# Split-precision (hi/lo float32r) first expert matmul with ScalarE, GpSimd and VectorE preparing the pieces; attention normalisation shortened and PE order in the attention loop rearranged

A Trainium2 kernel in raw Bass, reviewed for correctness before it was run.

## The reference

~~~python
import numpy as np
import jax
import jax.numpy as jnp
def _softmax(x, axis=-1):
    return jax.nn.softmax(x, axis=axis)
def _gelu(x):
    return jax.nn.gelu(x, approximate=True)
def _silu(x):
    return jax.nn.silu(x)
def _sigmoid(x):
    return jax.nn.sigmoid(x)
def _layernorm(x, axis=-1, eps=1e-05):
    m = jnp.mean(x, axis=axis, keepdims=True)
    v = jnp.var(x, axis=axis, keepdims=True)
    return (x - m) / jnp.sqrt(v + eps)
def _scatter_add(tgt, idx, src, axis=0):
    return tgt.at[idx].add(src)
def _segment_sum(src, seg, n):
    return jax.ops.segment_sum(src, seg, n)
kernel_name = 'mk_seq_postln_d1_jaxref_r8_cdbf9e'
def setup_inputs(seed: int=0):
    np.random.seed(seed)
    _w = jnp.asarray
    def _L0_attn_setup():
        import jax, jax.numpy as jnp
        import numpy as np
        N_HEADS = 16
        HEAD_DIM = 64
        DIM = 128
        BATCH = 2
        SEQ = 256
        key = jax.random.key(seed)
        ks = jax.random.split(key, 6)
        hd = N_HEADS * HEAD_DIM
        scale_in = 1.0 / np.sqrt(DIM)
        scale_out = 1.0 / np.sqrt(hd)
        return {'x': jax.random.normal(ks[0], (BATCH, SEQ, DIM), dtype=jnp.float32), 'Wq': jax.random.normal(ks[1], (DIM, hd), dtype=jnp.float32) * scale_in, 'Wk': jax.random.normal(ks[2], (DIM, hd), dtype=jnp.float32) * scale_in, 'Wv': jax.random.normal(ks[3], (DIM, hd), dtype=jnp.float32) * scale_in, 'Wo': jax.random.normal(ks[4], (hd, DIM), dtype=jnp.float32) * scale_out, 'bo': jnp.zeros((DIM,), dtype=jnp.float32)}
    _L0_attn_in = _L0_attn_setup()
    def _L0_ffn_setup():
        import jax, jax.numpy as jnp
        import numpy as np
        TOP_K = 2
        key = jax.random.key(seed)
        k1, k2, k3, k4 = jax.random.split(key, 4)
        B, S, H, F, E = (2, 256, 128, 352, 8)
        hidden_states = jax.random.normal(k1, (B, S, H), dtype=jnp.float32)
        wqkv = jax.random.normal(k2, (3 * E, H), dtype=jnp.float32) * 0.02
        w1 = jax.random.normal(k3, (E, 2 * F, H), dtype=jnp.float32) * 0.02
        w2 = jax.random.normal(k4, (E, H, F), dtype=jnp.float32) * 0.02
        return {'hidden_states': hidden_states, 'wqkv': wqkv, 'w1': w1, 'w2': w2}
    _L0_ffn_in = _L0_ffn_setup()
    _d = {'L0_attn_x': _L0_attn_in['x'], 'L0_attn_Wq': _L0_attn_in['Wq'], 'L0_attn_Wk': _L0_attn_in['Wk'], 'L0_attn_Wv': _L0_attn_in['Wv'], 'L0_attn_Wo': _L0_attn_in['Wo'], 'L0_attn_bo': _L0_attn_in['bo'], 'L0_ffn_wqkv': _L0_ffn_in['wqkv'], 'L0_ffn_w1': _L0_ffn_in['w1'], 'L0_ffn_w2': _L0_ffn_in['w2']}
    _x0 = _d['L0_attn_x']
    _d['L0_attn_x'] = jax.random.normal(jax.random.fold_in(jax.random.key(seed), 1), (2, 1024, 128), dtype=_x0.dtype)
    del _x0
    return _d
def reference(L0_attn_x, L0_attn_Wq, L0_attn_Wk, L0_attn_Wv, L0_attn_Wo, L0_attn_bo, L0_ffn_wqkv, L0_ffn_w1, L0_ffn_w2):
    def _L0_attn_ref(x, Wq, Wk, Wv, Wo, bo):
        import jax, jax.numpy as jnp
        import numpy as np
        N_HEADS = 16
        HEAD_DIM = 64
        DIM = 128
        BATCH = 2
        SEQ = 256
        b, s, _ = x.shape
        q = (x @ Wq).reshape(b, s, N_HEADS, HEAD_DIM)
        k = (x @ Wk).reshape(b, s, N_HEADS, HEAD_DIM)
        v = (x @ Wv).reshape(b, s, N_HEADS, HEAD_DIM)
        dot = jnp.einsum('bihd,bkhd->bhik', q, k)
        w = jax.nn.softmax(dot / jnp.sqrt(jnp.float32(HEAD_DIM)), axis=-1)
        a = jnp.einsum('bhij,bjhd->bihd', w, v)
        a = a.reshape(b, s, N_HEADS * HEAD_DIM)
        return a @ Wo + bo
    def _L0_ffn_ref(hidden_states, wqkv, w1, w2):
        import jax, jax.numpy as jnp
        import numpy as np
        TOP_K = 2
        b, s, h = hidden_states.shape
        E = w1.shape[0]
        mixed = hidden_states @ wqkv.T
        q, k, v = jnp.split(mixed, 3, axis=-1)
        q = q.astype(jnp.float32)
        k = k.astype(jnp.float32)
        v = v.astype(jnp.float32)
        attn = jax.nn.softmax(q[..., :, None] * k[..., None, :], axis=-1)
        logits = jnp.einsum('bsej,bsj->bse', attn, v).reshape(-1, E)
        top_logits, idx = jax.lax.top_k(logits, TOP_K)
        scores = jax.nn.softmax(top_logits.astype(jnp.float32), axis=-1).astype(hidden_states.dtype)
        N = b * s
        x = hidden_states.reshape(N, h)
        token_ids = jnp.repeat(jnp.arange(N), TOP_K)
        expert_ids = idx.reshape(-1)
        x_rep = x[token_ids]
        out = jnp.zeros_like(x_rep)
        for e in range(E):
            h1 = x_rep @ w1[e].T
            a, g = jnp.split(h1, 2, axis=-1)
            he = jax.nn.silu(a) * g @ w2[e].T
            out = out + jnp.where((expert_ids == e)[:, None], he, jnp.zeros((), out.dtype))
        out = out * scores.reshape(-1, 1)
        combined = out.reshape(N, TOP_K, h).sum(axis=1)
        return combined.reshape(b, s, h)
    x = L0_attn_x
    x = _layernorm(x + _L0_attn_ref(x, L0_attn_Wq, L0_attn_Wk, L0_attn_Wv, L0_attn_Wo, L0_attn_bo), axis=-1)
    x = _layernorm(x + _L0_ffn_ref(x, L0_ffn_wqkv, L0_ffn_w1, L0_ffn_w2), axis=-1)
    return x
_drawn_inputs = setup_inputs
def setup_inputs(seed=0):
    import zlib
    import numpy as np
    out = dict(_drawn_inputs(seed))
    spreads = {'L0_attn_bo': (0.0, 0.1)}
    factors = {'L0_ffn_wqkv': 8.0, 'L0_ffn_w1': 8.0, 'L0_ffn_w2': 8.0}
    for name, (base, spread) in spreads.items():
        noise = np.random.default_rng([zlib.crc32(name.encode()), seed]).standard_normal(out[name].shape)
        drawn = base * np.exp(spread * noise) if base else spread * noise
        out[name] = jnp.asarray(drawn.astype(out[name].dtype))
    for name, factor in factors.items():
        out[name] = (out[name] * factor).astype(out[name].dtype)
    return out
~~~

## The kernel before

This version passed the check below.

~~~python
from contextlib import ExitStack
import concourse.bass as bass
from concourse import mybir
ALU = mybir.AluOpType
ACT = mybir.ActivationFunctionType
AX = mybir.AxisListType
F32 = mybir.dt.float32
F32R = mybir.dt.float32r
F16 = mybir.dt.float16
P = 128
B, S, D = 2, 1024, 128
H, HD = 16, 64
E, F = 8, 352
T = B * S // P
TB = S // P
PAIRS = B * H // 2
VW = 2 * HD + 1
EPS = 1e-5
SCALE = HD ** -0.5
EXP_BIAS = 4.0
V_TOP = 32768.0
POOL_COLS = 832
CH = 8
PCH = 2 * CH
LEAD_S = 3
LEAD_M = 14
PRO_MISC = 9
MISC = 10
F_CHUNKS = [(0, 128), (128, 128), (256, 96)]
def load_and_values(nc, io, mem):
    with ExitStack() as ctx:
        sb = lambda name, shape, dt: ctx.enter_context(nc.sbuf_tensor(name, shape, dt))
        sem = lambda name: ctx.enter_context(nc.semaphore(name))
        xT = sb("xT", [P, T * P], F32)
        wv = sb("wv", [P, H * HD], F32)
        bo = sb("bo", [P, D], F32)
        tops = sb("tops", [P, 2], F32)
        alltops = sb("alltops", [P, 2], F32)
        bound = sb("bound", [P, 2], F32)
        vt = sb("vt", [P, 2, H, VW], F16)
        vps = ctx.enter_context(nc.psum_tensor("vps", [P, 2, 2, 512], F32))
        s_x, s_xT, s_wv, s_bo = sem("s_x"), sem("s_xT"), sem("s_wv"), sem("s_bo")
        s_top, s_alltop, s_bound = sem("s_top"), sem("s_alltop"), sem("s_bound")
        s_zero, s_ident = sem("s_zero"), sem("s_ident")
        s_ones = sem("s_ones")
        s_vps, s_vhi, s_vlo = sem("s_vps"), sem("s_vhi"), sem("s_vlo")
        s_vout = [sem("s_vout0"), sem("s_vout1")]
        block = ctx.enter_context(nc.Block())
        @block.sync
        def _(sp):
            sp.dma_start(xT[:], io["xT"]).then_inc(s_xT, 16)
            sp.dma_start(wv[:], io["Wv"]).then_inc(s_wv, 16)
            sp.dma_start(mem["y"][:], io["x"].rearrange("b (t p) d -> p (b t) d", p=P)).then_inc(s_x, 16)
            sp.dma_start(bo[:], io["bo"].rearrange("(a d) -> a d", a=1).broadcast_to([P, D])).then_inc(s_bo, 16)
            for t in range(T):
                sp.wait_ge(s_vhi, 2 * t + 2)
                sp.wait_ge(s_vlo, 2 * t + 2)
                b, i = divmod(t, TB)
                dst = io["v_dram"][b * H // 2:(b + 1) * H // 2, :, i, :].rearrange("j p c -> p j c")
                sp.dma_start(dst, vt[:, t % 2].rearrange("p (j a) c -> p j (a c)", a=2)).then_inc(s_vout[t % 2], 16)
            for k in range(2):
                sp.wait_ge(s_vout[k], 16 * T // 2)
        @block.gpsimd
        def _(pool):
            nc.gpsimd.memset(mem["ident"][:], 0.0).then_inc(s_zero, 1)
            pool.wait_ge(s_zero, 1)
            nc.gpsimd.affine_select(out=mem["ident"][:], in_=mem["ident"][:], compare_op=ALU.not_equal, fill=1.0,
                                    base=0, pattern=[[-1, P]], channel_multiplier=1).then_inc(s_ident, 1)
            pool.wait_ge(s_top, 2)
            nc.gpsimd.partition_all_reduce(alltops[:], tops[:], P, bass.bass_isa.ReduceOp.max).then_inc(s_alltop, 1)
            pool.wait_ge(s_ident, 1)
        @block.vector
        def _(dve):
            nc.vector.memset(vt[:, :, :, HD:HD + 1], 1.0).then_inc(s_ones, 1)
            dve.wait_ge(s_xT, 16)
            nc.vector.tensor_reduce(tops[:, 0:1], xT[:], AX.X, ALU.max, apply_absolute_value=True).then_inc(s_top, 1)
            dve.wait_ge(s_wv, 16)
            nc.vector.tensor_reduce(tops[:, 1:2], wv[:], AX.X, ALU.max, apply_absolute_value=True).then_inc(s_top, 1)
            dve.wait_ge(s_alltop, 1)
            nc.vector.scalar_tensor_tensor(out=bound[:, 0:1], in0=alltops[:, 0:1], scalar=D / V_TOP,
                                           in1=alltops[:, 1:2], op0=ALU.mult, op1=ALU.mult).then_inc(s_bound, 1)
            dve.wait_ge(s_bound, 1)
            nc.vector.tensor_scalar(mem["vinv"][:], bound[:, 0:1], 1e-30, None, ALU.max).then_inc(s_bound, 1)
            dve.wait_ge(s_bound, 2)
            nc.vector.reciprocal(mem["vscale"][:], mem["vinv"][:]).then_inc(s_bound, 1)
            dve.wait_ge(s_x, 16)
            dve.wait_ge(s_bo, 16)
            nc.vector.tensor_tensor(mem["y"][:], mem["y"][:], bo[:].unsqueeze(1).broadcast_to([P, T, D]), ALU.add)
            dve.wait_ge(s_bound, 3)
            for t in range(T):
                for h in range(2):
                    dve.wait_ge(s_vhi, 2 * t + h + 1)
                    part = vt[:, t % 2, h * H // 2:(h + 1) * H // 2, :]
                    nc.vector.scalar_tensor_tensor(
                        out=part[:, :, HD + 1:VW], in0=vps[:, t % 2, h, :].rearrange("p (h c) -> p h c", c=HD),
                        scalar=mem["vscale"][:, 0:1], in1=part[:, :, 0:HD],
                        op0=ALU.mult, op1=ALU.subtract).then_inc(s_vlo, 1)
            dve.wait_ge(s_ones, 1)
        @block.scalar
        def _(act):
            act.wait_ge(s_bound, 3)
            act.wait_ge(s_ones, 1)
            for t in range(T):
                if t >= 2:
                    act.wait_ge(s_vout[t % 2], 16 * (t // 2))
                for h in range(2):
                    act.wait_ge(s_vps, 2 * t + h + 1)
                    part = vt[:, t % 2, h * H // 2:(h + 1) * H // 2, :]
                    nc.scalar.activation(part[:, :, 0:HD], vps[:, t % 2, h, :].rearrange("p (h c) -> p h c", c=HD),
                                         ACT.Copy, scale=mem["vscale"][:, 0:1]).then_inc(s_vhi, 1)
        @block.tensor
        def _(pe):
            pe.wait_ge(s_xT, 16)
            pe.wait_ge(s_wv, 16)
            for t in range(T):
                for h in range(2):
                    if t >= 2:
                        pe.wait_ge(s_vlo, 2 * (t - 2) + h + 1)
                    nc.tensor.matmul(vps[:, t % 2, h, :], xT[:, t * P:(t + 1) * P], wv[:, h * 512:(h + 1) * 512],
                                     start=True, stop=True).then_inc(s_vps, 1)
def attention(nc, io, mem):
    with ExitStack() as ctx:
        sb = lambda name, shape, dt: ctx.enter_context(nc.sbuf_tensor(name, shape, dt))
        sem = lambda name: ctx.enter_context(nc.semaphore(name))
        wqk = sb("wqk", [P, 2, P], F32)
        xTb = sb("xTb", [P, S], F32)
        hi = sb("hi", [P, 2, S], F32R)
        lo = sb("lo", [P, 2, S], F32R)
        q_hh = sb("q_hh", [P, 2, 2, S], F32R)
        q_lm = sb("q_lm", [P, 2, 2, S], F32R)
        k_hl = sb("k_hl", [P, 2, 2, S], F32R)
        k_h1 = sb("k_h1", [P, 2, 2, S], F32R)
        vbuf = sb("vbuf", [P, 2, TB, 2, VW], F16)
        mx = sb("mx", [P, 2, TB], F32)
        negm = sb("negm", [TB, 2, P], F32R)
        p32 = sb("p32", [P, 4, 1024], F32)
        ph = sb("ph", [P, 4, 1024], F16)
        pl = sb("pl", [P, 4, 1024], F16)
        rec = sb("rec", [P, 2, 4], F32)
        aoT = sb("aoT", [P, 4, P], F32)
        sps = ctx.enter_context(nc.psum_tensor("sps", [P, 2, 1024], F32))
        mps = ctx.enter_context(nc.psum_tensor("mps", [P, 1024], F32))
        ops = ctx.enter_context(nc.psum_tensor("ops", [P, 512], F32))
        misc = ctx.enter_context(nc.psum_tensor("misc", [P, 512], F32))
        O = ops[:, 0:4 * (HD + 1)].rearrange("p (q c) -> p q c", c=HD + 1)
        s_w, s_v, s_wo, s_negm = sem("s_w"), sem("s_v"), sem("s_wo"), sem("s_negm")
        s_head = [sem("s_head0"), sem("s_head1")]
        s_scores, s_maxmm, s_misc, s_pv = sem("s_scores"), sem("s_maxmm"), sem("s_misc"), sem("s_pv")
        s_exp, s_hi = sem("s_exp"), sem("s_hi")
        s_mx, s_subv, s_used, s_oevac = sem("s_mx"), sem("s_subv"), sem("s_used"), sem("s_oevac")
        s_rec, s_init, s_subp = sem("s_rec"), sem("s_init"), sem("s_subp")
        block = ctx.enter_context(nc.Block())
        @block.sync
        def _(sp):
            def ready(x):
                return sp.snap(sp.to_reg(x))
            def load_projection(pair_of_batch, token):
                column = pair_of_batch * P
                sp.dma_start(wqk[:, 0, :], io["Wq"][:, bass.ds(column, P)]).then_inc(s_w, 16)
                sp.dma_start(wqk[:, 1, :], io["Wk"][:, bass.ds(column, P)]).then_inc(s_w, 16)
                sp.dma_start(xTb[:], io["xT"][:, bass.ds(token, S)]).then_inc(s_w, 16)
            def load_values(pair, par):
                sp.dma_start(vbuf[:, par], io["v_dram"][bass.ds(pair, 1), :, :, :].rearrange(
                    "o p t (a c) -> p (o t) a c", a=2)).then_inc(s_v, 16)
            def spread_head(par, a):
                r = slice(HD * a, HD * a + HD)
                for dst, src in ((q_hh[0:HD, par, a, :], hi[r, 0, :]), (q_hh[HD:P, par, a, :], hi[r, 0, :]),
                                 (q_lm[0:HD, par, a, :], lo[r, 0, :]), (k_hl[0:HD, par, a, :], hi[r, 1, :]),
                                 (k_hl[HD:P, par, a, :], lo[r, 1, :]), (k_h1[0:HD, par, a, :], hi[r, 1, :])):
                    sp.dma_start(dst.bitcast(F32), src.bitcast(F32)).then_inc(s_head[a], 16)
            sp.dma_start(mem["wo"][:, 1, :], io["Wo"][0:P, :]).then_inc(s_wo, 16)
            load_projection(0, 0)
            load_values(0, 0)
            sp.wait_ge(s_used, 4)
            spread_head(0, 0)
            spread_head(0, 1)
            load_projection(1, 0)
            sp.wait_ge(s_used, 8)
            for a in range(2):
                sp.wait_ge(s_head[a], 96)
                spread_head(1, a)
            with sp.Fori(0, PAIRS // 2) as it:
                for par in range(2):
                    pp = it * 2 + par
                    next_pair = ready((pp + 1) % PAIRS)
                    wo_row = ready(pp % (H // 2) * P)
                    pair_of_batch = ready((pp + 2) % (H // 2))
                    token = ready((pp + 2) % PAIRS // (H // 2) * S)
                    values_loaded = ready(16 * pp + 16)
                    values_used = ready(PCH * pp + LEAD_S + 1)
                    wo_loaded = ready(16 * pp + 16)
                    wo_used = ready(MISC * pp + 4)
                    projected = ready(MISC * pp + 8)
                    pair_split = ready(PRO_MISC + MISC * pp + 9)
                    head_scored = [ready(PCH * pp + CH), ready(PCH * pp + PCH)]
                    head_spread = ready(96 * pp + 192)
                    sp.wait_ge(s_v, values_loaded)
                    sp.wait_ge(s_scores, values_used)
                    load_values(next_pair, 1 - par)
                    sp.wait_ge(s_misc, wo_used)
                    sp.wait_ge(s_wo, wo_loaded)
                    sp.dma_start(mem["wo"][:, par, :], io["Wo"][bass.ds(wo_row, P), :]).then_inc(s_wo, 16)
                    sp.wait_ge(s_misc, projected)
                    load_projection(pair_of_batch, token)
                    sp.wait_ge(s_used, pair_split)
                    sp.wait_ge(s_scores, head_scored[0])
                    sp.wait_ge(s_head[0], head_spread)
                    spread_head(par, 0)
                    sp.wait_ge(s_scores, head_scored[1])
                    sp.wait_ge(s_head[1], head_spread)
                    spread_head(par, 1)
            for a in range(2):
                sp.wait_ge(s_head[a], 96 * (PAIRS + 2))
            sp.wait_ge(s_v, 16 * (PAIRS + 1))
            sp.wait_ge(s_w, 48 * (PAIRS + 2))
            sp.wait_ge(s_wo, 16 * PAIRS + 16)
        @block.tensor
        def _(pe):
            def scores(par, a, c, n, first_of_head):
                half, kk = divmod(c, CH // 2)
                q = slice(half * 512, half * 512 + 512)
                if first_of_head is not None:
                    pair, head = first_of_head
                    pe.wait_ge(s_head[a], 96 * pair + 96)
                    pe.wait_ge(s_negm, 16 * head + 16)
                buf = c % 2
                if n is not None:
                    pe.wait_ge(s_exp, n - 1)
                for kt in range(2):
                    k = slice((2 * kk + kt) * P, (2 * kk + kt + 1) * P)
                    out = sps[:, buf, kt * 512:(kt + 1) * 512]
                    nc.tensor.matmul(out, k_hl[:, par, a, k], q_hh[:, par, a, q], start=True, stop=False)
                    mm = nc.tensor.matmul(out, k_h1[0:HD + 1, par, a, k], q_lm[0:HD + 1, par, a, q],
                                          start=False, stop=True)
                mm.then_inc(s_scores, 1)
            def maxima(par, a, qt, item, pair=None):
                if pair is not None:
                    pe.wait_ge(s_head[a], 96 * pair + 96)
                if item is not None:
                    pe.wait_ge(s_mx, item)
                for kh in range(2):
                    mm = nc.tensor.matmul(mps[:, kh * 512:(kh + 1) * 512], q_hh[:, par, a, qt * P:(qt + 1) * P],
                                          k_hl[:, par, a, kh * 512:(kh + 1) * 512], start=True, stop=True)
                mm.then_inc(s_maxmm, 1)
            def project(k, job, loads):
                if k == 0:
                    pe.wait_ge(s_w, loads)
                pe.wait_ge(s_used, job)
                nc.tensor.matmul(misc[:], wqk[:, k // 2, :], xTb[:, k % 2 * 512:(k % 2 + 1) * 512],
                                 start=True, stop=True).then_inc(s_misc, 1)
            def turn_maxima(a, job, items):
                pe.wait_ge(s_mx, items)
                pe.wait_ge(s_used, job)
                nc.tensor.transpose(misc[0:TB, 0:P], mx[:, a, :], mem["ident"][:]).then_inc(s_misc, 1)
            def turn_output(par, half, job, units):
                pe.wait_ge(s_oevac, units)
                pe.wait_ge(s_used, job)
                for q in range(4):
                    mm = nc.tensor.transpose(misc[:, q * P:(q + 1) * P], mem["ao"][:, par, 4 * half + q, :],
                                             mem["ident"][:])
                mm.then_inc(s_misc, 1)
            def project_output(par, job, loads):
                pe.wait_ge(s_wo, loads)
                pe.wait_ge(s_used, job)
                for q in range(4):
                    mm = nc.tensor.matmul(misc[:, q * P:(q + 1) * P], aoT[:, q, :], mem["wo"][:, par, :],
                                          start=True, stop=True)
                mm.then_inc(s_misc, 1)
            def values(par, a, c, n, pair):
                half, kk = divmod(c, CH // 2)
                if a == 0 and c == 0:
                    pe.wait_ge(s_v, 16 * pair + 16)
                pe.wait_ge(s_subv, n + 1)
                pe.wait_ge(s_subp, n + 1)
                if kk == 0:
                    pe.wait_ge(s_oevac, 4 * pair + 2 * a + half + 1)
                buf = c % 4
                for kt in range(2):
                    v = vbuf[:, par, 2 * kk + kt, a, :]
                    for q in range(4):
                        w = slice(kt * 512 + q * P, kt * 512 + (q + 1) * P)
                        nc.tensor.matmul(O[:, q, :], ph[:, buf, w], v[:, 0:HD + 1],
                                         start=(kk == 0 and kt == 0 and q == 0), stop=False, skip_group_check=True)
                        nc.tensor.matmul(O[:, q, 0:HD], ph[:, buf, w], v[:, HD + 1:VW],
                                         start=False, stop=False, skip_group_check=True)
                        mm = nc.tensor.matmul(O[:, q, :], pl[:, buf, w], v[:, 0:HD + 1], start=False,
                                              stop=(kk == CH // 2 - 1 and kt == 1 and q == 3), skip_group_check=True)
                mm.then_inc(s_pv, 1)
            for pair in range(2):
                for k in range(4):
                    project(k, 4 * pair + k, 48 * pair + 48)
            for item in range(LEAD_M):
                a, qt = divmod(item, TB)
                maxima(0, a, qt, item, 0 if qt == 0 else None)
                if item == TB:
                    turn_maxima(0, PRO_MISC - 1, TB)
            pe.wait_ge(s_init, 1)
            scores(0, 0, 0, None, (0, 0))
            scores(0, 0, 1, None, None)
            scores(0, 0, 2, 2, None)
            with pe.Fori(0, PAIRS // 2) as it:
                for par in range(2):
                    pp = it * 2 + par
                    job = PRO_MISC + MISC * pp
                    for s in range(PCH):
                        n = PCH * pp + s
                        over, t = divmod(s + LEAD_S, PCH)
                        sa, sc = divmod(t, CH)
                        scores((par + over) % 2, sa, sc, n + LEAD_S,
                               (pp + over, 2 * (pp + over) + sa) if sc == 0 else None)
                        over, t = divmod(s + LEAD_M, PCH)
                        ma, qt = divmod(t, TB)
                        maxima((par + over) % 2, ma, qt, n + LEAD_M, pp + over if qt == 0 else None)
                        values(par, s // CH, s % CH, n, pp)
                        if s == 1:
                            turn_output(1 - par, 0, job, 4 * pp + 1)
                        if s == 2:
                            turn_maxima(1, job + 1, PCH * pp + 16)
                        if s == 3:
                            project_output(1 - par, job + 2, 16 * pp + 16)
                        if s == 4:
                            turn_output(1 - par, 1, job + 3, 4 * pp + 1)
                        if s == 5:
                            project_output(1 - par, job + 4, 16 * pp + 16)
                        if 6 <= s < 10:
                            project(s - 6, job + 5 + s - 6, 48 * pp + 144)
                        if s == 10:
                            turn_maxima(0, job + 9, PCH * pp + 24)
            job = PRO_MISC + MISC * PAIRS
            for half in range(2):
                turn_output(1, half, job + 2 * half, 4 * PAIRS + 1)
                project_output(1, job + 2 * half + 1, 16 * PAIRS + 16)
        @block.scalar
        def _(act):
            def exps(c, n):
                act.wait_ge(s_scores, n + 1)
                buf = q = n if c is None else c
                nc.scalar.activation(p32[:, q % 4, :], sps[:, buf % 2, :], ACT.Exp, bias=EXP_BIAS, scale=SCALE)
                nc.scalar.activation(ph[:, q % 4, :], sps[:, buf % 2, :], ACT.Exp, bias=EXP_BIAS, scale=SCALE).then_inc(s_exp, 1)
            def send_max(par, a, jobs, sent):
                act.wait_ge(s_used, jobs)
                if sent is not None:
                    act.wait_ge(s_negm, sent)
                act.dma_start(q_lm[HD:HD + 1, par, a, :].bitcast(F32),
                              negm[:, a, :].bitcast(F32)).then_inc(s_negm, 16)
            def round_piece(k, job, spread):
                if spread is not None and k == 0:
                    for a in range(2):
                        act.wait_ge(s_head[a], spread)
                act.wait_ge(s_misc, job + 1)
                nc.scalar.copy(hi[:, k // 2, k % 2 * 512:(k % 2 + 1) * 512], misc[:]).then_inc(s_hi, 1)
            for pair in range(2):
                for k in range(4):
                    round_piece(k, 4 * pair + k, 96 * pair if pair else None)
            send_max(0, 0, PRO_MISC, None)
            exps(None, 0)
            exps(None, 1)
            exps(None, 2)
            with act.Fori(0, PAIRS // 2) as it:
                for par in range(2):
                    pp = it * 2 + par
                    for s in range(PCH):
                        exps((s + LEAD_S) % CH, PCH * pp + s + LEAD_S)
                        if 6 <= s < 10:
                            k = s - 6
                            round_piece(k, PRO_MISC + MISC * pp + 5 + k, 96 * pp + 192)
                        if s == 2:
                            send_max(par, 1, PRO_MISC + MISC * pp + 2, 32 * pp + 16)
                        if s == 10:
                            send_max(1 - par, 0, PRO_MISC + MISC * pp + MISC, 32 * pp + 32)
            act.wait_ge(s_negm, 16 * (2 * PAIRS + 1))
        @block.gpsimd
        def _(pool):
            def low_parts(c, n):
                pool.wait_ge(s_exp, n + 1)
                nc.gpsimd.tensor_tensor(pl[:, c % 4, 0:POOL_COLS], p32[:, c % 4, 0:POOL_COLS],
                                        ph[:, c % 4, 0:POOL_COLS], ALU.subtract).then_inc(s_subp, 1)
            low_parts(0, 0)
            low_parts(1, 1)
            low_parts(2, 2)
            with pool.Fori(0, PAIRS * PCH // 4) as it:
                for s in range(4):
                    low_parts(s + LEAD_S, it * 4 + s + LEAD_S)
        @block.vector
        def _(dve):
            def reduce_max(slot, qt, item):
                dve.wait_ge(s_maxmm, item + 1)
                nc.vector.tensor_reduce(mx[:, slot, qt:qt + 1], mps[:], AX.X, ALU.max).then_inc(s_mx, 1)
            def low_parts(c, n):
                dve.wait_ge(s_exp, n + 1)
                nc.vector.tensor_tensor(pl[:, c % 4, POOL_COLS:], p32[:, c % 4, POOL_COLS:],
                                        ph[:, c % 4, POOL_COLS:], ALU.subtract).then_inc(s_subv, 1)
            def rest_of_piece(k, job, pieces):
                dve.wait_ge(s_hi, pieces)
                cols = slice(k % 2 * 512, (k % 2 + 1) * 512)
                nc.vector.tensor_tensor(lo[:, k // 2, cols], misc[:], hi[:, k // 2, cols],
                                        ALU.subtract).then_inc(s_used, 1)
            def negate_maxima(a, job, sent):
                if sent is not None:
                    dve.wait_ge(s_negm, sent)
                dve.wait_ge(s_misc, job + 1)
                nc.vector.tensor_scalar(negm[:, a, :], misc[0:TB, 0:P], -1.0, None, ALU.mult).then_inc(s_used, 1)
            def take_turned(job):
                dve.wait_ge(s_misc, job + 1)
                nc.vector.tensor_copy(aoT[:].rearrange("p q t -> p (q t)"), misc[:]).then_inc(s_used, 1)
            def add_output(batch, half, job):
                dve.wait_ge(s_misc, job + 1)
                y = mem["y"][:, bass.ds(batch * TB + 4 * half, 4), :]
                nc.vector.tensor_tensor(y, misc[:].rearrange("p (q d) -> p q d", q=4), y, ALU.add).then_inc(s_used, 1)
            def normalise(par, a, half, unit):
                dve.wait_ge(s_pv, 4 * unit + 4)
                nc.vector.reciprocal(rec[:, 0, :], O[:, :, HD]).then_inc(s_rec, 1)
                dve.wait_ge(s_rec, 2 * unit + 1)
                nc.vector.tensor_scalar(rec[:, 1, :], rec[:, 0, :], mem["vinv"][:, 0:1], None,
                                        ALU.mult).then_inc(s_rec, 1)
                dve.wait_ge(s_rec, 2 * unit + 2)
                nc.vector.tensor_tensor(mem["ao"][:, par, 4 * half:4 * half + 4, a * HD:(a + 1) * HD], O[:, :, 0:HD],
                                        rec[:, 1, :].unsqueeze(2).broadcast_to([P, 4, HD]),
                                        ALU.mult).then_inc(s_oevac, 1)
            nc.vector.memset(k_h1[HD:HD + 1].bitcast(F32), 1.0).then_inc(s_init, 1)
            nc.vector.memset(mem["ao"][:, 1], 0.0).then_inc(s_oevac, 1)
            for pair in range(2):
                for k in range(4):
                    rest_of_piece(k, 4 * pair + k, 4 * pair + k + 1)
            for item in range(LEAD_M):
                reduce_max(item // TB, item % TB, item)
                if item == TB:
                    negate_maxima(0, PRO_MISC - 1, None)
            low_parts(0, 0)
            with dve.Fori(0, PAIRS // 2) as it:
                for par in range(2):
                    pp = it * 2 + par
                    job = PRO_MISC + MISC * pp
                    for s in range(PCH):
                        n = PCH * pp + s
                        ma, qt = divmod((s + LEAD_M) % PCH, TB)
                        if s in (4, 8, 12):
                            u = s // 4 - 1
                            normalise(par, u // 2, u % 2, 4 * pp + u)
                        reduce_max(ma, qt, n + LEAD_M)
                        low_parts((s + 1) % CH, n + 1)
                        before = (pp + PAIRS - 1) % PAIRS // (H // 2)
                        if s in (1, 4):
                            take_turned(job + s - 1)
                        if s == 2:
                            negate_maxima(1, job + 1, 32 * pp + 16)
                        if s in (3, 5):
                            add_output(before, s // 4, job + s - 1)
                        if 6 <= s < 10:
                            rest_of_piece(s - 6, job + 5 + s - 6, 4 * pp + 9 + s - 6)
                        if s == 10:
                            negate_maxima(0, job + 9, 32 * pp + 16)
                    normalise(par, 1, 1, 4 * pp + 3)
            job = PRO_MISC + MISC * PAIRS
            for half in range(2):
                take_turned(job + 2 * half)
                add_output(B - 1, half, job + 2 * half + 1)
def norm_and_gates(nc, io, mem):
    with ExitStack() as ctx:
        sb = lambda name, shape, dt: ctx.enter_context(nc.sbuf_tensor(name, shape, dt))
        sem = lambda name: ctx.enter_context(nc.semaphore(name))
        sq = sb("sq", [P, T, D], F32)
        st = sb("st", [P, 6, T], F32)
        wg = sb("wg", [P, 3 * E], F32)
        mixed = sb("mixed", [P, T, 3 * E], F32)
        prod = sb("prod", [P, T, E, E], F32)
        pv = sb("pv", [P, T, E, E], F32)
        g = sb("g", [P, 12, T, E], F32)
        one = sb("one", [P, 8, T], F32)
        rank = sb("rank", [P, E], F32)
        tps = ctx.enter_context(nc.psum_tensor("tps", [P, 2, 512], F32))
        gps = ctx.enter_context(nc.psum_tensor("gps", [P, 512], F32))
        s_wg, s_chain, s_sq, s_root = sem("s_wg"), sem("s_chain"), sem("s_sq"), sem("s_root")
        s_x1, s_turn, s_copied, s_mixed = sem("s_x1"), sem("s_turn"), sem("s_copied"), sem("s_mixed")
        s_shift, s_exp = sem("s_shift"), sem("s_exp")
        block = ctx.enter_context(nc.Block())
        @block.sync
        def _(sp):
            sp.dma_start(wg[:], io["wqkvT"]).then_inc(s_wg, 16)
            sp.wait_ge(s_wg, 16)
        @block.tensor
        def _(pe):
            pe.wait_ge(s_x1, 1)
            for t in range(T):
                if t >= 8 and t % 4 == 0:
                    pe.wait_ge(s_copied, t // 4 - 1)
                tr = nc.tensor.transpose(tps[:, t // 4 % 2, t % 4 * P:(t % 4 + 1) * P], mem["y"][:, t, :],
                                         mem["ident"][:])
                if t % 4 == 3:
                    tr.then_inc(s_turn, 1)
            pe.wait_ge(s_wg, 16)
            for t in range(T):
                if t % 4 == 0:
                    pe.wait_ge(s_copied, t // 4 + 1)
                mm = nc.tensor.matmul(gps[:, t * 3 * E:(t + 1) * 3 * E], mem["x1T"][:, t * P:(t + 1) * P], wg[:],
                                      start=True, stop=True)
            mm.then_inc(s_mixed, 1)
        @block.scalar
        def _(act):
            layer_norm_act(nc, act, mem["y"], sq, st, s_chain, s_sq, s_root)
            for k in range(T // 4):
                act.wait_ge(s_turn, k + 1)
                nc.scalar.copy(mem["x1T"][:, k * 512:(k + 1) * 512], tps[:, k % 2, :]).then_inc(s_copied, 1)
            act.wait_ge(s_shift, 1)
            nc.scalar.activation(prod[:], prod[:], ACT.Exp).then_inc(s_exp, 1)
            act.wait_ge(s_shift, 2)
            nc.scalar.activation(one[:, 2, :], one[:, 1, :], ACT.Exp).then_inc(s_exp, 1)
        @block.vector
        def _(dve):
            steps = [0]
            def then(ins):
                steps[0] += 1
                ins.then_inc(s_chain, 1)
                dve.wait_ge(s_chain, steps[0])
            layer_norm_dve(nc, dve, then, mem["y"], mem["y"], sq, st, s_sq, s_root, s_x1)
            for e in range(E):
                last = nc.vector.memset(rank[:, e:e + 1], float(E - e))
            then(last)
            dve.wait_ge(s_mixed, 1)
            then(nc.vector.tensor_copy(mixed[:].rearrange("p t c -> p (t c)"), gps[:, 0:T * 3 * E]))
            q, k, v = (mixed[:, :, i * E:(i + 1) * E] for i in range(3))
            full = [P, T, E, E]
            rows = lambda x: x.unsqueeze(3).broadcast_to(full)
            cols = lambda x: x.unsqueeze(2).broadcast_to(full)
            then(nc.vector.tensor_tensor(prod[:], rows(q), cols(k), ALU.mult))
            then(nc.vector.tensor_reduce(g[:, 0], prod[:], AX.X, ALU.max))
            nc.vector.tensor_tensor(prod[:], prod[:], rows(g[:, 0]), ALU.subtract).then_inc(s_shift, 1)
            dve.wait_ge(s_exp, 1)
            then(nc.vector.tensor_reduce(g[:, 1], prod[:], AX.X, ALU.add))
            then(nc.vector.tensor_tensor(pv[:], prod[:], cols(v), ALU.mult))
            then(nc.vector.tensor_reduce(g[:, 2], pv[:], AX.X, ALU.add))
            then(nc.vector.reciprocal(g[:, 3], g[:, 1]))
            then(nc.vector.tensor_tensor(g[:, 4], g[:, 2], g[:, 3], ALU.mult))
            each = lambda x: x.unsqueeze(2).broadcast_to([P, T, E])
            ranks = rank[:].unsqueeze(1).broadcast_to([P, T, E])
            def largest(logits, top, first, hot, scratch):
                then(nc.vector.tensor_reduce(top, logits, AX.X, ALU.max))
                then(nc.vector.tensor_tensor(scratch, logits, each(top), ALU.is_equal))
                then(nc.vector.tensor_tensor(scratch, scratch, ranks, ALU.mult))
                then(nc.vector.tensor_reduce(first, scratch, AX.X, ALU.max))
                then(nc.vector.tensor_tensor(hot, ranks, each(first), ALU.is_equal))
            largest(g[:, 4], one[:, 4, :], one[:, 5, :], g[:, 5], g[:, 6])
            then(nc.vector.scalar_tensor_tensor(out=g[:, 7], in0=g[:, 5], scalar=-3e38, in1=g[:, 4],
                                                op0=ALU.mult, op1=ALU.add))
            largest(g[:, 7], one[:, 6, :], one[:, 7, :], g[:, 8], g[:, 6])
            nc.vector.tensor_tensor(one[:, 1, :], one[:, 6, :], one[:, 4, :], ALU.subtract).then_inc(s_shift, 1)
            dve.wait_ge(s_exp, 2)
            then(nc.vector.tensor_scalar(one[:, 3, :], one[:, 2, :], 1.0, None, ALU.add))
            then(nc.vector.reciprocal(one[:, 0, :], one[:, 3, :]))
            then(nc.vector.tensor_tensor(one[:, 5, :], one[:, 2, :], one[:, 0, :], ALU.mult))
            then(nc.vector.tensor_tensor(g[:, 9], g[:, 5], each(one[:, 0, :]), ALU.mult))
            then(nc.vector.tensor_tensor(g[:, 10], g[:, 8], each(one[:, 5, :]), ALU.mult))
            then(nc.vector.tensor_tensor(mem["gate"][:], g[:, 9], g[:, 10], ALU.add))
def layer_norm_act(nc, act, src, sq, st, s_chain, s_sq, s_root):
    act.wait_ge(s_chain, 3)
    nc.scalar.activation(sq[:], src[:], ACT.Square).then_inc(s_sq, 1)
    act.wait_ge(s_chain, 5)
    nc.scalar.activation(st[:, 4, :], st[:, 3, :], ACT.Sqrt).then_inc(s_root, 1)
def layer_norm_dve(nc, dve, then, src, dst, sq, st, s_sq, s_root, s_done):
    full = [P, T, D]
    each = lambda x: x.unsqueeze(2).broadcast_to(full)
    then(nc.vector.tensor_reduce(st[:, 0, :], src[:], AX.X, ALU.add))
    then(nc.vector.tensor_scalar(st[:, 1, :], st[:, 0, :], 1.0 / D, None, ALU.mult))
    then(nc.vector.tensor_tensor(src[:], src[:], each(st[:, 1, :]), ALU.subtract))
    dve.wait_ge(s_sq, 1)
    then(nc.vector.tensor_reduce(st[:, 2, :], sq[:], AX.X, ALU.add))
    then(nc.vector.tensor_scalar(st[:, 3, :], st[:, 2, :], 1.0 / D, EPS, ALU.mult, ALU.add))
    dve.wait_ge(s_root, 1)
    then(nc.vector.reciprocal(st[:, 5, :], st[:, 4, :]))
    nc.vector.tensor_tensor(dst[:], src[:], each(st[:, 5, :]), ALU.mult).then_inc(s_done, 1)
def experts(nc, io, mem):
    BL = T // 4
    NC = len(F_CHUNKS)
    UNITS = BL * 2
    with ExitStack() as ctx:
        sb = lambda name, shape, dt: ctx.enter_context(nc.sbuf_tensor(name, shape, dt))
        sem = lambda name: ctx.enter_context(nc.semaphore(name))
        w1 = sb("w1", [P, 2, 2 * F], F32)
        w2 = sb("w2", [P, 2, NC, D], F32)
        silu = sb("silu", [P, 2, 512], F32)
        he = sb("he", [P, 2, 512], F32)
        part = sb("part", [P, 4, D], F32)
        aps = ctx.enter_context(nc.psum_tensor("aps", [P, 2, 512], F32))
        gps = ctx.enter_context(nc.psum_tensor("gps2", [P, 2, 512], F32))
        yps = ctx.enter_context(nc.psum_tensor("yps", [P, 2, 512], F32))
        s_w = [sem("s_we0"), sem("s_we1")]
        s_h, s_silu, s_he, s_y, s_part, s_add = (sem(n) for n in ("s_h", "s_silu", "s_he", "s_y", "s_part", "s_add"))
        block = ctx.enter_context(nc.Block())
        @block.sync
        def _(sp):
            def ready(x):
                return sp.snap(sp.to_reg(x))
            def load(e, par):
                sp.dma_start(w1[:, par, :], io["w1T"][bass.ds(e, 1), :, :].rearrange("o h f -> h (o f)"))\
                    .then_inc(s_w[par], 16)
                sp.dma_start(w2[:, par, 0:2, :], io["w2T"][bass.ds(e, 1), 0:2 * P, :].rearrange(
                    "o (c p) h -> p (o c) h", p=P)).then_inc(s_w[par], 16)
                sp.dma_start(w2[0:F - 2 * P, par, 2, :], io["w2T"][bass.ds(e, 1), 2 * P:F, :].rearrange(
                    "o p h -> (o p) h")).then_inc(s_w[par], 16)
            load(0, 0)
            load(1, 1)
            with sp.Fori(0, E // 2 - 1) as it:
                for par in range(2):
                    expert = ready(it * 2 + par + 2)
                    used = ready(it * UNITS + (par + 1) * BL)
                    loaded = ready(it * 48 + 48)
                    sp.wait_ge(s_y, used)
                    sp.wait_ge(s_w[par], loaded)
                    load(expert, par)
            for par in range(2):
                sp.wait_ge(s_w[par], 48 * E // 2)
        @block.tensor
        def _(pe):
            def hidden(par, bl, c, k):
                off, n = F_CHUNKS[c]
                x = mem["x1T"][:, bl * 512:(bl + 1) * 512]
                nc.tensor.matmul(aps[0:n, k % 2, :], w1[:, par, off:off + n], x, start=True, stop=True)
                nc.tensor.matmul(gps[0:n, k % 2, :], w1[:, par, F + off:F + off + n], x,
                                 start=True, stop=True).then_inc(s_h, 1)
            def down(par, u, c, k, kk):
                pe.wait_ge(s_he, kk + 1)
                n = F_CHUNKS[c][1]
                for q in range(4):
                    mm = nc.tensor.matmul(yps[:, u % 2, q * D:(q + 1) * D], he[0:n, k % 2, q * P:(q + 1) * P],
                                          w2[0:n, par, c, :], start=(c == 0 and q == 0), stop=(c == NC - 1 and q == 3),
                                          skip_group_check=True)
                if c == NC - 1:
                    mm.then_inc(s_y, 1)
            with pe.Fori(0, E // 2) as it:
                for u in range(UNITS):
                    par, bl = divmod(u, BL)
                    unit = it * UNITS + u
                    if bl == 0:
                        pe.wait_ge(s_w[par], it * 48 + 48)
                    for c in range(NC):
                        k = u * NC + c
                        kk = unit * NC + c
                        if c >= 2:
                            pe.wait_ge(s_he, kk - 1)
                        hidden(par, bl, c, k)
                        if c:
                            down(par, u, c - 1, k - 1, kk - 1)
                    down(par, u, NC - 1, k, kk)
        @block.scalar
        def _(act):
            with act.Fori(0, E // 2) as it:
                for u in range(UNITS):
                    for c in range(NC):
                        k = u * NC + c
                        kk = it * (UNITS * NC) + k
                        n = F_CHUNKS[c][1]
                        act.wait_ge(s_h, kk + 1)
                        nc.scalar.activation(silu[0:n, k % 2, :], aps[0:n, k % 2, :], ACT.Silu).then_inc(s_silu, 1)
        @block.vector
        def _(dve):
            def gated(k, kk, n):
                dve.wait_ge(s_silu, kk + 1)
                nc.vector.tensor_tensor(he[0:n, k % 2, :], silu[0:n, k % 2, :], gps[0:n, k % 2, :],
                                        ALU.mult).then_inc(s_he, 1)
            with dve.Fori(0, E // 2) as it:
                for u in range(UNITS):
                    par, bl = divmod(u, BL)
                    unit = it * UNITS + u
                    for c in range(NC):
                        k = u * NC + c
                        gated(k, unit * NC + c, F_CHUNKS[c][1])
                    dve.wait_ge(s_y, unit + 1)
                    gate = mem["gate"][:, bl * 4:(bl + 1) * 4, bass.ds(it * 2 + par, 1)].broadcast_to([P, 4, D])
                    nc.vector.tensor_tensor(part[:], yps[:, u % 2, :].rearrange("p (q d) -> p q d", q=4), gate,
                                            ALU.mult).then_inc(s_part, 1)
                    dve.wait_ge(s_part, unit + 1)
                    y = mem["acc"][:, bl * 4:(bl + 1) * 4, :]
                    nc.vector.tensor_tensor(y, y, part[:], ALU.add).then_inc(s_add, 1)
def finish(nc, io, mem):
    with ExitStack() as ctx:
        sb = lambda name, shape, dt: ctx.enter_context(nc.sbuf_tensor(name, shape, dt))
        sem = lambda name: ctx.enter_context(nc.semaphore(name))
        sq = sb("sq2", [P, T, D], F32)
        st = sb("st2", [P, 6, T], F32)
        s_chain, s_sq, s_root, s_done, s_out = (sem(n) for n in ("s_chain2", "s_sq2", "s_root2", "s_done", "s_out"))
        block = ctx.enter_context(nc.Block())
        @block.scalar
        def _(act):
            layer_norm_act(nc, act, mem["acc"], sq, st, s_chain, s_sq, s_root)
        @block.vector
        def _(dve):
            steps = [0]
            def then(ins):
                steps[0] += 1
                ins.then_inc(s_chain, 1)
                dve.wait_ge(s_chain, steps[0])
            layer_norm_dve(nc, dve, then, mem["acc"], mem["acc"], sq, st, s_sq, s_root, s_done)
        @block.sync
        def _(sp):
            sp.wait_ge(s_done, 1)
            sp.dma_start(io["out"].rearrange("b (t p) d -> p (b t) d", p=P), mem["acc"][:]).then_inc(s_out, 16)
            sp.wait_ge(s_out, 16)
def bass_transformer_layer_moe(nc, x, xT, Wq, Wk, Wv, Wo, bo, wqkvT, w1T, w2T, out):
    io = dict(x=x, xT=xT, Wq=Wq, Wk=Wk, Wv=Wv, Wo=Wo, bo=bo, wqkvT=wqkvT, w1T=w1T, w2T=w2T, out=out)
    io["v_dram"] = nc.dram_tensor("v_dram", [PAIRS, P, TB, 2 * VW], F16, kind="Internal").ap()
    with ExitStack() as ctx:
        sb = lambda name, shape, dt: ctx.enter_context(nc.sbuf_tensor(name, shape, dt))
        mem = {
            "ident": sb("ident", [P, P], F32),
            "y": sb("y", [P, T, D], F32),
            "ao": sb("ao", [P, 2, TB, P], F32),
            "wo": sb("wo", [P, 2, D], F32),
            "vinv": sb("vinv", [P, 1], F32),
            "vscale": sb("vscale", [P, 1], F32),
        }
        load_and_values(nc, io, mem)
        attention(nc, io, mem)
        mem["x1T"] = sb("x1T", [P, T * P], F32)
        mem["gate"] = sb("gate", [P, T, E], F32)
        norm_and_gates(nc, io, mem)
        mem["acc"] = mem["y"]
        experts(nc, io, mem)
        finish(nc, io, mem)
def kernel(L0_attn_x, L0_attn_Wq, L0_attn_Wk, L0_attn_Wv, L0_attn_Wo, L0_attn_bo, L0_ffn_wqkv, L0_ffn_w1, L0_ffn_w2):
    import numpy as np
    import concourse.bacc as bacc
    from concourse.bass_utils import run_bass_kernel_spmd
    x = np.ascontiguousarray(L0_attn_x)
    ins = {
        "x": x,
        "xT": np.ascontiguousarray(x.reshape(B * S, D).T),
        "Wq": L0_attn_Wq, "Wk": L0_attn_Wk, "Wv": L0_attn_Wv, "Wo": L0_attn_Wo, "bo": L0_attn_bo,
        "wqkvT": np.ascontiguousarray(np.asarray(L0_ffn_wqkv).T),
        "w1T": np.ascontiguousarray(np.asarray(L0_ffn_w1).transpose(0, 2, 1)),
        "w2T": np.ascontiguousarray(np.asarray(L0_ffn_w2).transpose(0, 2, 1)),
    }
    nc = bacc.Bacc("TRN2", target_bir_lowering=False, num_devices=1)
    arrays, args = {}, []
    for name, a in ins.items():
        a = np.ascontiguousarray(a)
        arrays[f"in_{name}"] = a
        args.append(nc.dram_tensor(f"in_{name}", a.shape, mybir.dt.from_np(a.dtype), kind="ExternalInput").ap())
    args.append(nc.dram_tensor("out_0", (B, S, D), F32, kind="ExternalOutput").ap())
    bass_transformer_layer_moe(nc, *args)
    r = run_bass_kernel_spmd(nc, [arrays], core_ids=[0])
    return r.results[0]["out_0"]
~~~

## The change

The first expert projection moves from fp32 matmuls to three float32r matmuls over rounded and remainder parts of `w1` and `x1T`. ScalarE rounds, GpSimd takes the weight remainder and VectorE takes the activation remainder, with the weight pieces in the loop prepared half an expert ahead of their use. In attention, the `vinv` factor leaves the per-unit normalisation and is applied once when the turned output is copied out of PSUM, which removes a small dependent VectorE step. PE issues the next maxima before the next scores so that VectorE gets its work earlier.

~~~diff
--- before.py
+++ after.py
@@ -135,9 +135,9 @@
         negm = sb("negm", [TB, 2, P], F32R)
         p32 = sb("p32", [P, 4, 1024], F32)
         ph = sb("ph", [P, 4, 1024], F16)
         pl = sb("pl", [P, 4, 1024], F16)
-        rec = sb("rec", [P, 2, 4], F32)
+        rec = sb("rec", [P, 4], F32)
         aoT = sb("aoT", [P, 4, P], F32)
         sps = ctx.enter_context(nc.psum_tensor("sps", [P, 2, 1024], F32))
         mps = ctx.enter_context(nc.psum_tensor("mps", [P, 1024], F32))
         ops = ctx.enter_context(nc.psum_tensor("ops", [P, 512], F32))
@@ -303,15 +303,15 @@
                     pp = it * 2 + par
                     job = PRO_MISC + MISC * pp
                     for s in range(PCH):
                         n = PCH * pp + s
+                        over, t = divmod(s + LEAD_M, PCH)
+                        ma, qt = divmod(t, TB)
+                        maxima((par + over) % 2, ma, qt, n + LEAD_M, pp + over if qt == 0 else None)
                         over, t = divmod(s + LEAD_S, PCH)
                         sa, sc = divmod(t, CH)
                         scores((par + over) % 2, sa, sc, n + LEAD_S,
                                (pp + over, 2 * (pp + over) + sa) if sc == 0 else None)
-                        over, t = divmod(s + LEAD_M, PCH)
-                        ma, qt = divmod(t, TB)
-                        maxima((par + over) % 2, ma, qt, n + LEAD_M, pp + over if qt == 0 else None)
                         values(par, s // CH, s % CH, n, pp)
                         if s == 1:
                             turn_output(1 - par, 0, job, 4 * pp + 1)
                         if s == 2:
@@ -401,22 +401,20 @@
                 dve.wait_ge(s_misc, job + 1)
                 nc.vector.tensor_scalar(negm[:, a, :], misc[0:TB, 0:P], -1.0, None, ALU.mult).then_inc(s_used, 1)
             def take_turned(job):
                 dve.wait_ge(s_misc, job + 1)
-                nc.vector.tensor_copy(aoT[:].rearrange("p q t -> p (q t)"), misc[:]).then_inc(s_used, 1)
+                nc.vector.tensor_scalar(aoT[:].rearrange("p q t -> p (q t)"), misc[:], mem["vinv"][:, 0:1], None,
+                                        ALU.mult).then_inc(s_used, 1)
             def add_output(batch, half, job):
                 dve.wait_ge(s_misc, job + 1)
                 y = mem["y"][:, bass.ds(batch * TB + 4 * half, 4), :]
                 nc.vector.tensor_tensor(y, misc[:].rearrange("p (q d) -> p q d", q=4), y, ALU.add).then_inc(s_used, 1)
             def normalise(par, a, half, unit):
                 dve.wait_ge(s_pv, 4 * unit + 4)
-                nc.vector.reciprocal(rec[:, 0, :], O[:, :, HD]).then_inc(s_rec, 1)
-                dve.wait_ge(s_rec, 2 * unit + 1)
-                nc.vector.tensor_scalar(rec[:, 1, :], rec[:, 0, :], mem["vinv"][:, 0:1], None,
-                                        ALU.mult).then_inc(s_rec, 1)
-                dve.wait_ge(s_rec, 2 * unit + 2)
+                nc.vector.reciprocal(rec[:], O[:, :, HD]).then_inc(s_rec, 1)
+                dve.wait_ge(s_rec, unit + 1)
                 nc.vector.tensor_tensor(mem["ao"][:, par, 4 * half:4 * half + 4, a * HD:(a + 1) * HD], O[:, :, 0:HD],
-                                        rec[:, 1, :].unsqueeze(2).broadcast_to([P, 4, HD]),
+                                        rec[:].unsqueeze(2).broadcast_to([P, 4, HD]),
                                         ALU.mult).then_inc(s_oevac, 1)
             nc.vector.memset(k_h1[HD:HD + 1].bitcast(F32), 1.0).then_inc(s_init, 1)
             nc.vector.memset(mem["ao"][:, 1], 0.0).then_inc(s_oevac, 1)
             for pair in range(2):
@@ -575,16 +573,21 @@
     with ExitStack() as ctx:
         sb = lambda name, shape, dt: ctx.enter_context(nc.sbuf_tensor(name, shape, dt))
         sem = lambda name: ctx.enter_context(nc.semaphore(name))
         w1 = sb("w1", [P, 2, 2 * F], F32)
+        w1_hi = sb("w1_hi", [P, 2, 2 * F], F32R)
+        w1_lo = sb("w1_lo", [P, 2, 2 * F], F32R)
+        x_hi = sb("x_hi", [P, T * P], F32R)
+        x_lo = sb("x_lo", [P, T * P], F32R)
         w2 = sb("w2", [P, 2, NC, D], F32)
         silu = sb("silu", [P, 2, 512], F32)
         he = sb("he", [P, 2, 512], F32)
         part = sb("part", [P, 4, D], F32)
         aps = ctx.enter_context(nc.psum_tensor("aps", [P, 2, 512], F32))
         gps = ctx.enter_context(nc.psum_tensor("gps2", [P, 2, 512], F32))
         yps = ctx.enter_context(nc.psum_tensor("yps", [P, 2, 512], F32))
         s_w = [sem("s_we0"), sem("s_we1")]
+        s_xhi, s_xlo, s_whi, s_wlo = sem("s_xhi"), sem("s_xlo"), sem("s_whi"), sem("s_wlo")
         s_h, s_silu, s_he, s_y, s_part, s_add = (sem(n) for n in ("s_h", "s_silu", "s_he", "s_y", "s_part", "s_add"))
         block = ctx.enter_context(nc.Block())
         @block.sync
         def _(sp):
@@ -598,26 +601,29 @@
                 sp.dma_start(w2[0:F - 2 * P, par, 2, :], io["w2T"][bass.ds(e, 1), 2 * P:F, :].rearrange(
                     "o p h -> (o p) h")).then_inc(s_w[par], 16)
             load(0, 0)
             load(1, 1)
-            with sp.Fori(0, E // 2 - 1) as it:
+            with sp.Fori(0, E // 2) as it:
                 for par in range(2):
-                    expert = ready(it * 2 + par + 2)
+                    expert = ready((it * 2 + par + 2) % E)
                     used = ready(it * UNITS + (par + 1) * BL)
                     loaded = ready(it * 48 + 48)
                     sp.wait_ge(s_y, used)
                     sp.wait_ge(s_w[par], loaded)
                     load(expert, par)
             for par in range(2):
-                sp.wait_ge(s_w[par], 48 * E // 2)
+                sp.wait_ge(s_w[par], 48 * (E // 2 + 1))
         @block.tensor
         def _(pe):
             def hidden(par, bl, c, k):
                 off, n = F_CHUNKS[c]
-                x = mem["x1T"][:, bl * 512:(bl + 1) * 512]
-                nc.tensor.matmul(aps[0:n, k % 2, :], w1[:, par, off:off + n], x, start=True, stop=True)
-                nc.tensor.matmul(gps[0:n, k % 2, :], w1[:, par, F + off:F + off + n], x,
-                                 start=True, stop=True).then_inc(s_h, 1)
+                x = slice(bl * 512, (bl + 1) * 512)
+                for out, o in ((aps, off), (gps, F + off)):
+                    w = slice(o, o + n)
+                    nc.tensor.matmul(out[0:n, k % 2, :], w1_hi[:, par, w], x_hi[:, x], start=True, stop=False)
+                    nc.tensor.matmul(out[0:n, k % 2, :], w1_hi[:, par, w], x_lo[:, x], start=False, stop=False)
+                    mm = nc.tensor.matmul(out[0:n, k % 2, :], w1_lo[:, par, w], x_hi[:, x], start=False, stop=True)
+                mm.then_inc(s_h, 1)
             def down(par, u, c, k, kk):
                 pe.wait_ge(s_he, kk + 1)
                 n = F_CHUNKS[c][1]
                 for q in range(4):
@@ -625,14 +631,16 @@
                                           w2[0:n, par, c, :], start=(c == 0 and q == 0), stop=(c == NC - 1 and q == 3),
                                           skip_group_check=True)
                 if c == NC - 1:
                     mm.then_inc(s_y, 1)
+            pe.wait_ge(s_xlo, BL)
             with pe.Fori(0, E // 2) as it:
                 for u in range(UNITS):
                     par, bl = divmod(u, BL)
                     unit = it * UNITS + u
                     if bl == 0:
                         pe.wait_ge(s_w[par], it * 48 + 48)
+                        pe.wait_ge(s_wlo, it * 2 + par + 1)
                     for c in range(NC):
                         k = u * NC + c
                         kk = unit * NC + c
                         if c >= 2:
@@ -642,22 +650,49 @@
                             down(par, u, c - 1, k - 1, kk - 1)
                     down(par, u, NC - 1, k, kk)
         @block.scalar
         def _(act):
+            def round_w1(par, n):
+                act.wait_ge(s_w[par], n)
+                nc.scalar.copy(w1_hi[:, par, :], w1[:, par, :]).then_inc(s_whi, 1)
+            for bl in range(BL):
+                cols = slice(bl * 512, (bl + 1) * 512)
+                nc.scalar.copy(x_hi[:, cols], mem["x1T"][:, cols]).then_inc(s_xhi, 1)
+                if bl == 0:
+                    round_w1(0, 48)
             with act.Fori(0, E // 2) as it:
                 for u in range(UNITS):
+                    if u == BL // 2:
+                        round_w1(1, it * 48 + 48)
+                    if u == BL + BL // 2:
+                        round_w1(0, it * 48 + 96)
                     for c in range(NC):
                         k = u * NC + c
                         kk = it * (UNITS * NC) + k
                         n = F_CHUNKS[c][1]
                         act.wait_ge(s_h, kk + 1)
                         nc.scalar.activation(silu[0:n, k % 2, :], aps[0:n, k % 2, :], ACT.Silu).then_inc(s_silu, 1)
+        @block.gpsimd
+        def _(pool):
+            def rest_of_w1(par, n):
+                pool.wait_ge(s_whi, n)
+                nc.gpsimd.tensor_tensor(w1_lo[:, par, :], w1[:, par, :], w1_hi[:, par, :],
+                                        ALU.subtract).then_inc(s_wlo, 1)
+            rest_of_w1(0, 1)
+            with pool.Fori(0, E // 2) as it:
+                rest_of_w1(1, it * 2 + 2)
+                rest_of_w1(0, it * 2 + 3)
         @block.vector
         def _(dve):
             def gated(k, kk, n):
                 dve.wait_ge(s_silu, kk + 1)
                 nc.vector.tensor_tensor(he[0:n, k % 2, :], silu[0:n, k % 2, :], gps[0:n, k % 2, :],
                                         ALU.mult).then_inc(s_he, 1)
+            for bl in range(BL):
+                cols = slice(bl * 512, (bl + 1) * 512)
+                dve.wait_ge(s_xhi, bl + 1)
+                nc.vector.tensor_tensor(x_lo[:, cols], mem["x1T"][:, cols], x_hi[:, cols],
+                                        ALU.subtract).then_inc(s_xlo, 1)
             with dve.Fori(0, E // 2) as it:
                 for u in range(UNITS):
                     par, bl = divmod(u, BL)
                     unit = it * UNITS + u
~~~

## The check

The check is the build for the chip, then a run in the instruction-level simulator with its race detector on. The run must end, and the outputs must be finite and agree with the reference within bounds. The ways it can end:

A. it passes
B. a data race: two accesses to the same memory (SBUF, PSUM or DRAM) that nothing orders, a PSUM bank conflict among them
C. a semaphore race: a wait that different increments can meet, or an increment or clear that is not ordered with a wait and can change what the wait sees
D. deadlock or hang: instructions wait on each other for ever, whether the build finds the cycle, the simulator stops, or the run times out
E. NaN or inf turns up in an output or on the way
F. wrong values: finite, but they differ from the reference by more than the check allows
G. a read of memory that was never written or still holds another tile's data, or an access out of bounds
H. the build refuses the kernel: no space, an operand or instruction that the hardware rules do not allow, or a check of the builder such as low-precision accumulation
I. the chip stops the program with an error

## The review, before the run

**Attention, PE order.** `maxima(n+14)` now precedes `scores(n+3)`.
- It waits for `s_mx >= n+14`, which VectorE reaches in its trip n-1. That trip needs values up to n-2, and trip n-2's low parts and misc jobs. Those need at most `scores(n+1)`, which PE issued in trip n-2. Nothing upstream needs `scores(n+3)`, so there is no cycle.
- The `s_head` waits of `maxima` fall at s=2 and s=10, for pair pp+1. Those spreads run in SP trip pp-1, gated by `s_scores` at 16pp-8 and 16pp. Both counts are reached before pair pp starts in the PE loop.
- Slot reuse in `p32`, `ph` and `pl` depends on `scores(n)` following `values(n-4)`, which still holds. `load_values` waits for 16pp+4 scores. That item is issued in trip 16pp, after the last values of pair pp-1.
- `mx` row reuse is unaffected: `turn_maxima` at s=2 and s=10 still precedes the maxima that refill its row.

**Normalise.**
- `s_rec` gets one increment per unit and is waited at `unit + 1`, so the counts agree.
- `rec` has a single buffer. The reciprocal of unit u+1 waits on `s_pv`, whose first matmul waited on `s_oevac` for unit u, so the earlier read of `rec` is finished.
- `vinv` comes from `partition_all_reduce` and is equal on every partition. Scaling after the transpose is therefore the same mathematics.
- `ao` is now bounded by about 32768 in fp32, and the zeroed `ao[:, 1]` stays zero.

**Experts, counts.** BL=4, UNITS=8, four trips.
- `s_w[par]`: one load before the loop plus four in it gives 5×48=240. The last ScalarE wait is 3·48+96=240 and SP's final wait is 48·5. The wrapped index loads 2,4,6,0 and 3,5,7,1.
- `s_whi`: 1+2·4=9, and GpSimd's last wait is 2·3+3=9.
- `s_wlo`: PE waits for 2it+1 and 2it+2, which match GpSimd's order.
- `s_xlo`: four increments, waited at BL. Each follows `s_xhi`, so `x_hi` is covered too.
- Only one load per parity is in flight, because SP waits for `loaded` first. Partial DMA counts cannot satisfy a wait.

**Experts, reuse.**
- `w1[:, par]` is now read by ScalarE and GpSimd instead of PE. SP reloads it after `s_y`. PE reached that count only after `s_wlo` for the same expert, which follows both readers.
- `w1_hi` and `w1_lo` are rewritten only after the new load, itself issued after `s_y` of the last reading unit. The chain is PE, SP, DMA, ScalarE, GpSimd.
- ScalarE blocks at u=2 on a load gated by `s_y >= 8it`, and at u=6 on one gated by `8it+4`. Neither needs the silu work behind the wait.

**PSUM.** `aps`, `gps2` and `yps` take six banks. Each three-matmul group opens and closes before the next one starts in its bank. The `s_he` waits protecting the banks are unchanged.

**Space and reads.** The new tiles bring the block to well under 100 KiB per partition. All 704 columns of `w1` are loaded on all 128 partitions.

**Numerics.** Only lo·lo is dropped, the same three-product form that the score matmuls already use. The router stays in fp32.

**Least trusted: GpSimd's part.**
- `nc.gpsimd.tensor_tensor` writing float32r is new. Earlier float32r outputs came from ScalarE and VectorE, while GpSimd already handled mixed F32/F16 operands.
- Its last subtraction is redundant, and its last `s_wlo` increment has no waiter. It reads `w1[:, 0]` and `w1_hi[:, 0]`, which `sq2` and `st2` probably overlay in `finish`. Ordering there rests on the block boundary.
- The earlier version already relied on that boundary: the final `add_output` and the final `s_add` write were read by VectorE in the next block with no wait. That closes this doubt reasonably well.

A 0.86, B 0.04, C 0.01, D 0.02, E 0.005, F 0.02, G 0.005, H 0.035, I 0.005

Forecast: A

## The result

The version passed the check.

## Which parts matter

Each of these was run through the same check:

- the change without its part at lines 311 to 418 (from `over, t = divmod(s + LEAD_M, PCH)`) of the kernel before: was refused by the build ("IndexError: too many indices for AP: access pattern is 2-dimensional, but 3 were indexed /   line 752, in bass_transformer_layer_moe: attention(nc, io, mem) /   line 387, in attention: @block.vector")
- the change without its part at lines 602 to 619 (from `with sp.Fori(0, E // 2 - 1) as it:`) of the kernel before: deadlocked ("DeadlockException: Deadlock detected! / simulate(): machine quiescent with 32 timeline(s) still parked — deadlock: /   core 0 I-3500: parked on DeviceAcquire { device: Engine { engine: PE, component: WAIT_STAGE }, role: OTHER, parts: DeviceParts { mask: 65535, mode: 0 } }")
- the change without its part at lines 646 to 660 (from `with act.Fori(0, E // 2) as it:`) of the kernel before: deadlocked ("DeadlockException: Deadlock detected! / simulate(): machine quiescent with 7 timeline(s) still parked — deadlock: /   core 0 I-3230: parked on SemWait { wait: SyncWait { sync_type: semaphore, id: 153, ant_name: Some("s_y"), wait_mode: sem_ge_reg, wait_value: None, wait_reg: Some("SP_SP_tmp_3219_snap_3221") }, receive_overhead_ns: 0 }")

## Why

The version passed, so the counts and orderings below held in the simulator. Runs with a part left out bear on two of them.

**Weight loads against the rounding waits.** SP now runs `with sp.Fori(0, E // 2)` after two loads in front, so each `s_w[par]` gets 1 + 4 loads, 5·48 = 240. ScalarE's largest wait is `round_w1(0, it * 48 + 96)` at it=3, also 240. With the part at lines 602 to 619 left out, which also restores the old `hidden`, SP loads each parity four times, 192.

In that version ScalarE stands at u=6 of its last trip, before the silu of unit 30, waiting for 240. VectorE's `gated` waits for that silu and PE's `down` waits for `s_he`. The run deadlocked. The message shows only a parked PE stage, so the 192 against 240 comes from the code.

**Producers before PE's loop.** `pe.wait_ge(s_xlo, BL)` stands before the PE loop that increments `s_y`. The part at lines 646 to 660 spans the `x_hi`, `x_lo`, `w1_hi` and `w1_lo` producers. Without it `s_xlo` stays 0, PE never reaches `down`, and SP waits at `sp.wait_ge(s_y, used)` for 4. The deadlock message names `s_y` with an SP register.

**Where ScalarE blocks.** The load behind `round_w1(0, it * 48 + 96)` needs `s_y >= 8*it + 4`, hence the silu of unit 8·it+3. At u=6 that silu lies earlier in ScalarE's order. Placed at u=3 or earlier it would lie behind the wait and the engines would stop (not run).

**Reuse of `w1`, `w1_hi` and `w1_lo`.**
- SP reloads `w1[:, par]` after `s_y` covers that expert.
- PE got there only past `pe.wait_ge(s_wlo, it * 2 + par + 1)`, which follows GpSimd's subtraction and so ScalarE's rounding.
- Both pieces are rewritten only after the new load, by which time PE's `hidden` reads are done.

**Normalisation.**
- `rec` is now single. The reciprocal of unit u+1 waits on `s_pv`. The matmuls behind it waited for `s_oevac` at u+2, which is the memset's increment plus units 0 to u.
- `dve.wait_ge(s_rec, unit + 1)` matches one increment per unit. Left at `2 * unit + 1`, unit 1 would wait for 3 with 2 given (not run).
- Left out, the part at lines 311 to 418 was refused with "too many indices for AP". The old `rec[:, 0, :]` does not fit `rec` as `[P, 4]`, so shape and use must move together.

**Moving `vinv` past the transpose.** In `take_turned` the partition is a head column, no longer a token. The scaling stays right because `partition_all_reduce` makes `vinv` equal on all partitions. The reciprocal of the row sum differs per token and stays in `normalise`.

**PE order.** `maxima(n+14)` needs `s_mx >= n+14`, given in VectorE trip n-1. Up to that point VectorE needs `values` up to n-2 and the misc jobs of trip n-2. Those need at most `scores(n+1)`, which PE issued in trip n-2.

**Not settled.** The refused build never simulated the old PE order, so that step rests on the trace and the pass. The output margin of dropping lo·lo is unknown. The redundant last subtraction on GpSimd has no waiter on its `s_wlo` increment. The pass shows that the block boundary orders it or that nothing overlays its operands, but not which. No timing is shown.

## On a chip

A simulator pass does not show how GpSimd silicon rounds a float32r output of `nc.gpsimd.tensor_tensor`; nothing shown covers that. The SBUF page says a VectorE instruction with two SBUF inputs contends with a GpSimd instruction that reads SBUF, so the real cost of `w1_lo` beside VectorE's work also remains to be measured.

## The review in hindsight

The forecast was right. The deciding step was the count "one load before the loop plus four in it gives 5×48=240. The last ScalarE wait is 3·48+96=240". The run with that part left out deadlocked, as 192 against 240 predicts. The step on where ScalarE blocks also looked at what lies behind each wait, which equal totals do not show.

One step was weaker than it reads. The doubt about GpSimd's last subtraction was closed by comparison with "read by VectorE in the next block with no wait". That precedent is VectorE after VectorE, whereas the new case is a GpSimd read against another engine's later writes. No semaphore wait shown orders the two, and the overlay itself was called only probable. The pass bears the conclusion out but does not show which of the two facts carries it.

## What to carry to other kernels

When a stage is prepared ahead for the next loop trip, count the increments its last wait needs and extend the producer's loop to match; here, leaving the SP loop one trip short deadlocked the run. For each early wait, also check that what releases it does not depend on work behind it on the same engine. When a buffer's rank changes, move every index of it in the same edit, as the refused build shows.
